# A change to a kernel

A Trainium2 kernel in raw Bass. Each change is traced through the code before it is run; then its result is given, and at the end why.

## The inputs

From the reference program:

~~~python
kernel_name = 'mk_sandwich_d1_jaxref_r4_c83c6a'
~~~

The reference program's inputs, by name, type and shape:

~~~text
L0_attn_x: float32 [1, 4096, 512]
L0_attn_A_log: float32 [512, 16]
L0_attn_D_skip: float32 [512]
L0_attn_W_x: float32 [512, 96]
L0_attn_W_dt: float32 [64, 512]
L0_attn_b_dt: float32 [512]
L0_ffn_gate_w: float32 [512, 8]
L0_ffn_w1: float32 [8, 512, 2048]
L0_ffn_b1: float32 [8, 2048]
L0_ffn_w2: float32 [8, 2048, 512]
L0_ffn_b2: float32 [8, 512]
L0_ffn_wd: float32 [8, 512, 32]
L0_ffn_wu: float32 [8, 32, 512]
L0_ffn_sw1: float32 [512, 2048]
L0_ffn_sb1: float32 [2048]
L0_ffn_sw2: float32 [2048, 512]
L0_ffn_sb2: float32 [512]
L0_ffn_swd: float32 [512, 32]
L0_ffn_swu: float32 [32, 512]
~~~

## The kernel

This version passes the check below. Parts that the changes do not touch are left out, as marked.

~~~python
from contextlib import ExitStack
import concourse.bass as bass
from concourse import mybir
F32 = mybir.dt.float32
F32R = mybir.dt.float32r
I32 = mybir.dt.int32
ALU = mybir.AluOpType
ACT = mybir.ActivationFunctionType
AXX = mybir.AxisListType.X
P = 128
T, D = 4096, 512
NS, RANK = 16, 64
DT = D // P
CH = 512
CT = CH // P
NCH = T // CH
NT = T // P
E, K = 8, 2
# ... lines 19 to 21 left out
FC = FF // P
EPS = 1e-5
TG, NG = 2, NS // 2
# ... lines 25 to 34 left out
def prepare(nc, sem, const, early, x, A_log, D_skip, W_x, W_dt, b_dt, dt_d, dtx_d, bc_d, xT_d):
    ident, A_neg, eps, Dg = const["ident"], const["A_neg"], const["eps"], const["Dg"]
    NX = RANK + 2 * NS
    XR = 3
    with ExitStack() as ctx:
        def sb(name, shape, dt=F32):
            return ctx.enter_context(nc.sbuf_tensor(name, shape, dt))
# ... lines 42 to 45 left out
        alog = sb("alog", [P, DT, NS])
        dsk = sb("dsk", [P, DT])
        half = sb("a_minus_half", [P, CT])
        xn, xnT = ring("xn", XR, [P, CT, D]), ring("xnT", XR, [P, DT, CH])
        st, mv = ring("st", 2, [P, CT, 6]), ring("mv", 2, [P, CT, 2])
        sd, rstd, nmr = sb("sd", [P, CT]), ring("rstd", 2, [P, CT]), ring("nmr", 2, [P, CT])
        xpT = ring("xpT", 2, [NX + 1, CH])
        u, w1, zu, lg = (sb(n, [P, DT, CH]) for n in ("a_u", "a_w1", "a_relu_u", "a_lg"))
        def under_X(name, shape):
            return ctx.enter_context(nc.sbuf_tensor(name, shape, F32, side="right"))
        under_X("a_over_X", [P, early["over_X"]])
        dt, dx = ([sb(f"{n}0", [P, DT, CH]), under_X(f"{n}1", [P, DT, CH])] for n in ("a_dt", "a_dx"))
        psT = [ctx.enter_context(nc.psum_tensor(f"a_psT{q}", [P, CH], F32)) for q in range(2)]
        psX = ctx.enter_context(nc.psum_tensor("a_psX", [P, CH], F32))
        psZ = ctx.enter_context(nc.psum_tensor("a_psZ", [P, DT, CH], F32))
# ... lines 61 to 78 left out
        def _(sp):
            def load(c):
                after(sp, s_xT, (c - XR + 1) * DT)
                sp.dma_start(xn[c % XR][:, :, :], x[c * CH:(c + 1) * CH, :].rearrange("(t p) d -> p t d", p=P))\
                    .then_inc(s_xin[c % XR], 16)
            def columns(a, c):
                return a[:, :, c * CH:(c + 1) * CH].rearrange("a p t -> p a t")
# ... lines 86 to 88 left out
            def store_bc(c):
                sp.wait_ge(s_xpT, c + 1)
                sp.dma_start(bc_d[:, c * CH:(c + 1) * CH], xpT[c % 2][RANK:NX, :]).then_inc(s_obc[c % 2], 16)
# ... lines 92 to 96 left out
            def load_first_tables(j):
                sp.wait_ge(s_obc[0], 16)
                load_table(sp, bc_d, early["Bt"], early["s_B"], 0, j, 0)
                load_table(sp, bc_d, early["Ct"], early["s_C"], NS, j, 0)
# ... lines 101 to 127 left out
        def _(pool):
# ... lines 129 to 135 left out
            for c in range(NCH):
# ... lines 137 to 140 left out
                nc.gpsimd.tensor_scalar(nmr[q][:, :], mv[q][:, :, 0], -1.0, None, ALU.mult).then_inc(s_neg, 1)
# ... lines 142 to 145 left out
                nc.gpsimd.tensor_tensor(nmr[q][:, :], nmr[q][:, :], rstd[q][:, :], ALU.mult).then_inc(s_nm, 1)
        @block.scalar
        def _(act):
# ... lines 149 to 155 left out
            nc.scalar.activation(A_neg[:, :, :], alog[:, :, :], ACT.Exp).then_inc(s_ea, 1)
            def evacuate(c):
                after(act, s_dx, c - XR + 1)
                after(act, s_oxT[c % XR], c // XR * 16)
                for d in range(DT):
                    act.wait_ge(s_xT, c * DT + d + 1)
                    nc.scalar.copy(xnT[c % XR][:, d, :], psT[d % 2][:, :]).then_inc(s_xnT, 1)
# ... lines 163 to 168 left out
            def decay(c):
                act.wait_ge(s_z, c + 1)
                after(act, s_zu, c)
                after(act, s_w1, c)
                nc.scalar.activation(u[:, :, :], psZ[:, :, :], ACT.Abs).then_inc(s_az, 1)
                act.wait_ge(s_az, c + 1)
                nc.scalar.activation(u[:, :, :], u[:, :, :], ACT.Exp, scale=-1.0).then_inc(s_u, 1)
            def project(c):
# ... lines 177 to 179 left out
                nc.scalar.copy(xpT[c % 2][0:NX, :], psX[0:NX, :]).then_inc(s_xpT, 1)
# ... lines 181 to 184 left out
            for i in steps(0, 4):
# ... lines 186 to 191 left out
                if 0 <= i - 2 < NCH:
                    decay(i - 2)
# ... lines 194 to 196 left out
        def _(dve):
# ... lines 198 to 218 left out
            def finish(c):
# ... lines 220 to 227 left out
                v.tensor_tensor(dx[q][:, :, :], dt[q][:, :, :], xnT[c % XR][:, :, :], ALU.mult).then_inc(s_dx, 1)
# ... lines 229 to 233 left out
            v.tensor_scalar(A_neg[:, :, :], A_neg[:, :, :], -1.0, None, ALU.mult).then_inc(s_A, 1)
            dve.wait_ge(s_ident, 1)
            dve.wait_ge(s_w, 64)
            for d in range(DT):
                v.tensor_scalar(Dg[:, d, :], ident[:, :], dsk[:, d:d + 1], None, ALU.mult).then_inc(s_Dg, 1)
# ... lines 239 to 264 left out
                for d in range(DT):
                    pe.wait_ge(s_xnT, c * DT + d + 1)
                    last = nc.tensor.matmul(psX[0:NX, :], wx[:, d, :], xnT[c % XR][:, d, :],
                                            start=(d == 0), stop=(d == DT - 1))
                last.then_inc(s_xp, 1)
            pe.wait_ge(s_ident, 1)
            pe.wait_ge(s_w, 64)
            pe.wait_ge(s_pad, 3)
            for i in steps(0, 3):
                if 0 <= i - 1 < NCH:
                    turn(i - 1)
                if 0 <= i - 2 < NCH:
                    step_size(i - 2)
                if 0 <= i - 1 < NCH:
                    project(i - 1)
def load_table(sp, bc_d, tiles, sems, base, j, c):
    src = bc_d[base + j * TG:base + (j + 1) * TG, c * CH:(c + 1) * CH]
    sp.dma_start(tiles[j][:, :, :], src.partition_broadcast(P)).then_inc(sems[j], 16)
def load_pass(sp, dt_d, dtx_d, early, s):
    c, d, q = s // DT, s % DT, s % 2
    cols = slice(c * CH, (c + 1) * CH)
    sp.dma_start(early["dts"][q][:, :], dt_d[d, :, cols]).then_inc(early["s_ld"][q], 16)
    sp.dma_start(early["dtx"][q][:, :], dtx_d[d, :, cols]).then_inc(early["s_ld"][q], 16)
def load_skip(sp, xT_d, early, s):
    c, d = s // DT, s % DT
    sp.dma_start(early["sk"][:, :], xT_d[d, :, c * CH:(c + 1) * CH]).then_inc(early["s_sk"], 16)
# ... lines 291 to 307 stand in the diff
END = (NCH + 1) * NU
SPLIT = 6
W1_RING, W2_RING, HB_RING, HH_RING = 3, 3, 8, 4
FEW = NU + FC + 21 * CT
def due(b, unit):
    return (b + 1) * NU + unit
def mix(nc, sem, const, early, x, dt_d, dtx_d, bc_d, xT_d, w, ws_d, lgT_d, x1_d, xt_d, sh_d):
    ident, A_neg, mv1, Dg = const["ident"], const["A_neg"], const["mv_x1"], const["Dg"]
    Bt, Ct, dts, dtx, sk = (early[n] for n in ("Bt", "Ct", "dts", "dtx", "sk"))
    s_ld, s_sk, s_B, s_C = (early[n] for n in ("s_ld", "s_sk", "s_B", "s_C"))
    PASSES, UNITS = NCH * DT, NCH * NU
    with ExitStack() as ctx:
        def sb(name, shape, dt=F32):
            return ctx.enter_context(nc.sbuf_tensor(name, shape, dt))
        def two(name, shape):
            return [sb(f"{name}{q}", shape) for q in range(2)]
        w1 = [sb(f"w1_{k}", [P, 2, DT, P], F32R) for k in range(W1_RING)]
        w2 = [sb(f"w2_{k}", [P, 2, D], F32R) for k in range(W2_RING)]
        hb = sb("hb", [P, HB_RING, CH])
        u = [sb(f"u{k}", [P, CH]) for k in range(U_RING)]
        pr = [sb(f"pr{k}", [P, CH]) for k in range(PR_RING)]
        ys = two("ys", [P, CT, D])
        xn = two("xn2_", [P, D])
        (Xh, Xl), (L1h, L1l), L2 = const["X"], const["L1"], const["L2"]
        hh, hl = sb("hhs", [P, HH_RING, CH], F32R), sb("hls", [P, HH_RING, CH], F32R)
        g0, hh0 = sb("g0", [P, CH]), sb("b_low_h", [L3, CH], F32R)
# ... lines 334 to 336 left out
        carry, b1T = few[:, 0:NU], few[:, NU:NU + FC]
        st, st2 = (few[:, NU + FC + i * 6 * CT:NU + FC + (i + 1) * 6 * CT].rearrange("p (t n) -> p t n", t=CT)
                   for i in range(2))
        mv = few[:, NU + FC + 12 * CT:NU + FC + 14 * CT].rearrange("p (t n) -> p t n", t=CT)
        sd, rstd, nmr, sd2, rstd2, nmr2, half = (
            few[:, NU + FC + (14 + i) * CT:NU + FC + (15 + i) * CT] for i in range(7))
        psA = [ctx.enter_context(nc.psum_tensor(f"b_psA{q}", [P, CH], F32)) for q in range(2)]
        psY = ctx.enter_context(nc.psum_tensor("b_psY", [P, CT, P], F32))
        psH = ctx.enter_context(nc.psum_tensor("b_psH", [P, CH], F32))
        psS = [ctx.enter_context(nc.psum_tensor(f"b_psS{t}", [P, D], F32)) for t in range(BT)]
        s_c0, s_half = sem("b_carry_zero"), sem("b_minus_half")
        s_dA, s_u, s_h, s_cd, s_pd, s_y, s_yc = (
            sem(f"b_{n}") for n in ("dA", "u", "h", "carry", "hC", "y_added", "pass_added"))
        s_ys, s_st, s_mv, s_sd, s_rs, s_nm, s_yn, s_st2, s_mv1, s_sd2, s_rs2, s_nm2 = (
            sem(f"b_{n}") for n in ("y_out", "stats", "meanvar", "var_eps", "rstd", "nmr", "normed", "stats2",
                                    "meanvar_x1", "var_eps2", "rstd2", "nmr2"))
        s_x1 = [sem(f"b_x1_{q}") for q in range(2)]
        s_tile = sem("b_last_tiles")
        s_first = sem("b_first_weights_in")
        s_neg, s_neg2 = sem("b_minus_mean"), sem("b_minus_mean2")
        s_out = sem("b_x1_stored")
        s_xn, s_T, s_xhi, s_xlo = (sem(f"b_{n}") for n in ("x_normed", "x_turned", "x_hi", "x_lo"))
        s_xt = [sem(f"b_xt_stored{q}") for q in range(2)]
        s_w1 = [sem(f"b_w1_loaded{k}") for k in range(W1_RING)]
        s_w2 = [sem(f"b_w2_loaded{k}") for k in range(W2_RING)]
        s_mm1, s_ev, s_g, s_h0a, s_h0, s_hh, s_hl, s_mm2, s_yev = (
            sem(f"b_{n}") for n in ("hidden", "hidden_out", "gelu", "low_rank_hi", "low_rank_h", "h_hi", "h_lo", "mm2",
                                    "shared_out"))
        s_lgs = sem("b_logits_stored")
        s_sh = [sem(f"b_sh_stored{t}") for t in range(BT)]
        s_bias, s_b02 = sem("b_biases_in"), sem("b_bias_scaled")
        s_wr = [sem(f"b_raw_w_in{k}") for k in range(4)]
        s_wh, s_wl = sem("b_w_hi"), sem("b_w_lo")
        s_whs, s_wls = ([sem(f"b_w_{n}_stored{q}") for q in range(2)] for n in ("hi", "lo"))
        s_stat, s_lhi, s_llo, s_l2 = (sem(f"b_{n}") for n in ("static_in", "low_hi", "low_lo", "low_up"))
        block = ctx.enter_context(nc.Block("mix"))
        wd_raw = ys[1][:, 0, 0:DT * LR].rearrange("p (a n) -> p a n", a=DT)
        gate_raw = ys[1][:, 1, 0:DT * E].rearrange("p (a n) -> p a n", a=DT)
# ... lines 375 to 380 stand in the diff
            for q in range(2):
                eng.wait_ge(s_whs[q], n // 2 * 16)
                eng.wait_ge(s_wls[q], n // 2 * 16)
        def loaded(eng, s):
            eng.wait_ge(s_ld[s % 2], (s // 2 + 1) * 32)
        def C_in(eng, g):
            if g % NU < NS:
                eng.wait_ge(s_C[g % NS // TG], (g // NU + 1) * 16)
        def C_of(g):
            return Ct[g % NS // TG][:, g % TG, :]
        def blocks(g):
            return range(max(0, (g - FIRST) // NU - 3), min(FB, (g - FIRST) // NU))
        def turned(g):
            return range(max(0, (g - FIRST) // NU - 1), min(FB + 1, (g - FIRST) // NU))
        def weight_index(b, j):
            return b * FC + j - 1
        def ups_done(n):
            return n // FC * J + n % FC + 2
        @block.sync
        def _(sp):
            def next_pass(s):
                after(sp, s_yc, s - 1)
                load_pass(sp, dt_d, dtx_d, early, s)
            def next_skip(s):
                after(sp, s_yc, s)
                load_skip(sp, xT_d, early, s)
            def used(c, j):
                return (c - 1) * NU + (DT - 1) * NS + (j + 1) * TG
# ... lines 409 to 411 left out
            def next_C(c, j):
                sp.wait_ge(s_pd, used(c, j))
                load_table(sp, bc_d, Ct, s_C, NS, j, c)
# ... lines 415 to 428 left out
            def rows(a, c, t):
                return a[c * CH + t * P:c * CH + (t + 1) * P, :]
            def store_x1(c):
                for o in range(2):
                    sp.wait_ge(s_x1[o], (c + 1) * 16)
                sp.dma_start(x1_d[c * CH:(c + 1) * CH, :].rearrange("(t p) d -> p t d", p=P), ys[c % 2][:, :, :])\
# ... lines 435 to 441 left out
            def store_logits(b):
                sp.wait_ge(s_ev, b * J + 1)
                sp.dma_start(lgT_d[:, b * CH:(b + 1) * CH], g0[L3:L3 + E, :]).then_inc(s_lgs, 16)
# ... lines 445 to 451 left out
            for g in range(END):
                c, k = g // NU, g % NU
# ... lines 454 to 465 left out
                if g % NS == 2 and 0 < g // NS < PASSES - 1:
                    next_pass(g // NS + 1)
                if g % NS == 4 and 0 < g // NS < PASSES:
                    next_skip(g // NS)
                for j in range(NG):
                    if c + 1 < NCH and k == B_FREE + 2 * j:
                        next_B(c + 1, j)
                    if 0 < g - C_FREE - 2 * j < UNITS - NU and (g - C_FREE - 2 * j) % NU == 0 or g == C_FREE + 2 * j:
                        next_C((g - C_FREE - 2 * j) // NU + 1, j)
                if c > 0:
                    if k == 16:
                        store_x1(c - 1)
                    if k in (20, 23, 29, 32):
                        store_xt(c - 1, (20, 23, 29, 32).index(k))
                for b in blocks(g):
                    for t in range(BT):
                        if due(b, OUT_AT) + 1 + t == g:
                            store_sh(b, t)
                for b in turned(g):
                    if due(b, UP_AT[0]) + 4 == g:
                        store_logits(b)
            sp.wait_ge(s_out, 16 * NCH)
            for q in range(2):
                sp.wait_ge(s_xt[q], (FB + 1) * BT // 2 * 16)
            for t in range(BT):
                sp.wait_ge(s_sh[t], FB * 16)
# ... lines 492 to 507 stand in the diff
                act.wait_ge(s_yc, s + 1)
                if d == 0 and c >= 2:
                    act.wait_ge(s_out, (c - 1) * 16)
                    act.wait_ge(s_xn, (c - 1) * BT)
                nc.scalar.copy(ys[c % 2][:, :, d * P:(d + 1) * P], psY[:, :, :]).then_inc(s_ys, 1)
            def norm(c, t):
                act.wait_ge(s_nm, c + 1)
                nc.scalar.activation(ys[c % 2][:, t, :], ys[c % 2][:, t, :], ACT.Identity, bias=nmr[:, t:t + 1],
                                     scale=rstd[:, t:t + 1]).then_inc(s_yn, 1)
            def norm_x1(b, t):
                act.wait_ge(s_nm2, b + 1)
                after(act, s_T, b * BT + t - 1)
                after(act, s_xt[t % 2], (b * (BT // 2) + t // 2) * 16)
                after(act, s_sh[2 + t % 2], (b - 1) * 16)
                nc.scalar.activation(xn[t % 2][:, :], ys[b % 2][:, t, :], ACT.Identity, bias=nmr2[:, t:t + 1],
                                     scale=rstd2[:, t:t + 1]).then_inc(s_xn, 1)
            def x_hi(b, t):
                if b == 0 and t == 0:
                    act.wait_ge(early["s_last"][0], NCH // 2 * 16)
                    act.wait_ge(early["s_last"][1], NCH // 2 * 16)
                act.wait_ge(s_T, b * BT + t + 1)
                after(act, s_mm1, b * J)
                nc.scalar.copy(Xh[:, :, t * P:(t + 1) * P], psH[:, :].rearrange("p (a b) -> p a b", a=DT))\
                    .then_inc(s_xhi, 1)
            def hidden_out(b, j):
                act.wait_ge(s_mm1, b * J + j + 1)
                if j == 0:
                    after(act, s_h0, b)
                    after(act, s_lgs, b * 16)
                    nc.scalar.copy(g0[0:L3 + E, :], psH[0:L3 + E, :]).then_inc(s_ev, 1)
                    return
                n = weight_index(b, j)
                after(act, s_hl, n - HB_RING + 1)
                if n < HB_RING:
                    act.wait_ge(s_wl, FC)
                    act.wait_ge(s_bias, 32)
                nc.scalar.activation(hb[:, n % HB_RING, :], psH[:, :], ACT.Identity,
                                     bias=b1T[:, j - 1:j]).then_inc(s_ev, 1)
            def gelus(b, q):
                act.wait_ge(s_ev, b * J + 4 * q + 5)
                if q == 0:
                    nc.scalar.activation(g0[0:L3, :], g0[0:L3, :], ACT.Gelu).then_inc(s_g, 1)
                for j in (4 * q + 1, 4 * q + 3):
                    k = weight_index(b, j) % HB_RING
                    nc.scalar.activation(hb[:, k:k + 2, :], hb[:, k:k + 2, :], ACT.Gelu).then_inc(s_g, 1)
            def low_rank_hi(b):
                act.wait_ge(s_g, b * 9 + 1)
                after(act, s_mm2, (b - 1) * J + 1)
                nc.scalar.copy(hh0[:, :], g0[0:L3, :]).then_inc(s_h0a, 1)
            def h_hi(b, j):
                n = weight_index(b, j)
                act.wait_ge(s_g, b * 9 + (j - 1) // 2 + 2)
                if n >= HH_RING:
                    act.wait_ge(s_mm2, ups_done(n + 1 - HH_RING))
                o, k = n % HH_RING, n % HB_RING
                if n < HH_RING:
                    split_done(act, FC)
                nc.scalar.copy(hh[:, o:o + 2, :], hb[:, k:k + 2, :]).then_inc(s_hh, 1)
# ... lines 566 to 571 stand in the diff
                after(act, s_wl, i - 1)
                nc.scalar.copy(halves(hh, i), raw_pair(i)).then_inc(s_wh, 1)
            def static_hi():
                act.wait_ge(s_stat, 5 * 16)
                nc.scalar.copy(L1h[:, :, 0:L3].rearrange("p a (g n) -> p a g n", g=3),
                               wd_raw.unsqueeze(2).to_broadcast([P, DT, 3, LR])).then_inc(s_lhi, 1)
                nc.scalar.copy(L1h[:, :, L3:L3 + E], gate_raw).then_inc(s_lhi, 1)
# ... lines 579 to 585 stand in the diff
                if g == NU:
                    act.wait_ge(s_bias, 32)
                    nc.scalar.mul(b2bc[:, :], b2bc[:, :], SHARE).then_inc(s_b02, 1)
                if g % SPLIT == 2 and g // SPLIT < FC:
                    split_hi(g // SPLIT)
                if n == 0 and 0 < s <= PASSES:
                    take(s - 1)
                if c > 0:
                    if k in (5, 6, 7, 8):
                        norm(c - 1, k - 5)
                    if k in (18, 21, 27, 30):
                        norm_x1(c - 1, (18, 21, 27, 30).index(k))
                for b in turned(g):
                    for t in range(BT):
                        if due(b, X_HI_AT[t]) == g:
                            x_hi(b, t)
                    if due(b, UP_AT[0]) + 2 == g:
# ... lines 603 to 609 stand in the diff
                            gelus(b, q)
                    if due(b, LOW_HI_AT) == g:
                        low_rank_hi(b)
                    for i in range(FC // 2):
                        if due(b, HI_AT[i]) == g:
                            h_hi(b, 2 * i + 1)
        @block.vector
        def _(dve):
# ... lines 618 to 635 stand in the diff
                nc.vector.bn_stats(st[:, t, :], ys[c % 2][:, t, :]).then_inc(s_st, 1)
            def aggregate(c):
                after(dve, s_nm, c)
                dve.wait_ge(s_st, (c + 1) * CT)
                for t in range(CT):
                    nc.vector.bn_aggr(mv[:, t, :], st[:, t, :]).then_inc(s_mv, 1)
            def stats_x1(c, t):
                dve.wait_ge(s_x1[t // 2], (c + 1) * 16)
                nc.vector.bn_stats(st2[:, t, :], ys[c % 2][:, t, :]).then_inc(s_st2, 1)
            def aggregate_x1(c):
                dve.wait_ge(s_st2, (c + 1) * CT)
                for t in range(CT):
                    nc.vector.bn_aggr(mv1[:, c * CT + t, :], st2[:, t, :]).then_inc(s_mv1, 1)
            def x_lo(b, t):
                dve.wait_ge(s_xhi, b * BT + t + 1)
                cols = slice(t * P, (t + 1) * P)
                nc.vector.tensor_tensor(Xl[:, :, cols], psH[:, :].rearrange("p (a b) -> p a b", a=DT),
                                        Xh[:, :, cols].bitcast(F32), ALU.subtract).then_inc(s_xlo, 1)
            def low_rank_lo(b):
                dve.wait_ge(s_h0a, b + 1)
                third = slice(2 * LR, L3)
                nc.vector.tensor_tensor(hh0[third, :], g0[third, :], hh0[third, :].bitcast(F32), ALU.subtract)\
                    .then_inc(s_h0, 1)
            def shared_out(b, t):
                if b < FB - 1:
                    dve.wait_ge(s_mm2, (b + 1) * J)
# ... lines 662 to 668 left out
                nc.vector.scalar_tensor_tensor(yst[t][:, :], psS[t][:, :], SHARE, b2bc[:, :], ALU.mult, ALU.add)\
# ... lines 670 to 675 left out
                                        L1h[:, :, 0:L3].rearrange("p a (g n) -> p a g n", g=3).bitcast(F32),
                                        ALU.subtract).then_inc(s_llo, 1)
                nc.vector.tensor_tensor(L1l[:, :, L3:L3 + E], gate_raw, L1h[:, :, L3:L3 + E].bitcast(F32),
                                        ALU.subtract).then_inc(s_llo, 1)
                nc.vector.tensor_tensor(L2[LR:2 * LR, :], wu_raw[LR:2 * LR, :], L2[LR:2 * LR, :].bitcast(F32),
                                        ALU.subtract).then_inc(s_l2, 1)
            for g in range(END):
                c, k = g // NU, g % NU
                if g == 10:
                    static_lo()
                for b in turned(g):
                    for t in range(BT):
                        if due(b, X_LO_AT[t]) == g:
                            x_lo(b, t)
                for b in blocks(g):
                    if due(b, OUT_AT) == g:
                        for t in range(BT):
                            shared_out(b, t)
                    if due(b, LOW_LO_AT) == g:
                        low_rank_lo(b)
                if c > 0 and k == 3:
                    for t in range(CT):
                        stats(c - 1, t)
                    aggregate(c - 1)
                if c > 0 and k == 16:
# ... lines 701 to 708 stand in the diff
            def drive(g):
                s, n = g // NS, g % NS
                if n == 0:
                    loaded(pool, s)
                if g % NU < NS:
                    pool.wait_ge(s_B[n // TG], (g // NU + 1) * 16)
                after(pool, s_h, g - U_RING + 1)
                nc.gpsimd.tensor_tensor(u[g % U_RING][:, :], dtx[s % 2][:, :], Bt[n // TG][:, n % TG, :], ALU.mult)\
                    .then_inc(s_u, 1)
            def h_lo(b, j):
                n = weight_index(b, j)
                pool.wait_ge(s_hh, n // 2 + 1)
                o, k = n % HH_RING, n % HB_RING
                if n < HH_RING:
                    split_done(pool, FC)
                nc.gpsimd.tensor_tensor(hl[:, o, :], hb[:, k, :], hh[:, o, :].bitcast(F32),
                                        ALU.subtract).then_inc(s_hl, 1)
            def inverse(c):
                pool.wait_ge(s_mv, (c + 1) * CT)
                after(pool, s_yn, c * CT)
                nc.gpsimd.tensor_scalar(sd[:, :], mv[:, :, 1], EPS, None, ALU.add).then_inc(s_sd, 1)
                nc.gpsimd.tensor_scalar(nmr[:, :], mv[:, :, 0], -1.0, None, ALU.mult).then_inc(s_neg, 1)
                pool.wait_ge(s_sd, c + 1)
                nc.gpsimd.tensor_tensor(rstd[:, :], sd[:, :], half[:, :], ALU.pow).then_inc(s_rs, 1)
                pool.wait_ge(s_neg, c + 1)
                pool.wait_ge(s_rs, c + 1)
                nc.gpsimd.tensor_tensor(nmr[:, :], nmr[:, :], rstd[:, :], ALU.mult).then_inc(s_nm, 1)
            def residual(c, o):
                pool.wait_ge(s_yn, c * CT + o + 2)
                nc.gpsimd.dma_start(ys[c % 2][:, o:o + 2, :],
                                    x[c * CH + o * P:c * CH + (o + 2) * P, :].rearrange("(t p) d -> p t d", p=P),
                                    accum_op=ALU.add).then_inc(s_x1[o // 2], 16)
            def inverse_x1(b):
# ... lines 742 to 745 left out
                nc.gpsimd.tensor_scalar(nmr2[:, :], mv1[:, rows, 0], -1.0, None, ALU.mult).then_inc(s_neg2, 1)
                pool.wait_ge(s_sd2, b + 1)
                nc.gpsimd.tensor_tensor(rstd2[:, :], sd2[:, :], half[:, :], ALU.pow).then_inc(s_rs2, 1)
                pool.wait_ge(s_neg2, b + 1)
                pool.wait_ge(s_rs2, b + 1)
                nc.gpsimd.tensor_tensor(nmr2[:, :], nmr2[:, :], rstd2[:, :], ALU.mult).then_inc(s_nm2, 1)
            def split_lo(i):
                pool.wait_ge(s_wh, i + 1)
                after(pool, s_wls[i % 2], i // 2 * 16)
                nc.gpsimd.tensor_tensor(halves(hl, i), raw_pair(i), halves(hh, i).bitcast(F32), ALU.subtract)\
                    .then_inc(s_wl, 1)
            def load_w1(n):
                k = n % W1_RING
                if n == 0:
                    split_done(pool, FC // 2)
                if n >= W1_RING:
                    pool.wait_ge(s_mm1, ups_done(n - W1_RING))
                nc.gpsimd.dma_start(w1[k][:, :, :, :].rearrange("p h a f -> p (h a f)"),
                                    ws_d[n % FC, :, :, :].rearrange("p h x -> p (h x)")).then_inc(s_w1[k], 16)
            def load_w2(n):
                k = n % W2_RING
                if n == 0:
                    split_done(pool, FC)
                if n >= W2_RING:
                    pool.wait_ge(s_mm2, ups_done(n - W2_RING))
                nc.gpsimd.dma_start(w2[k][:, :, :].rearrange("p h d -> p (h d)"),
                                    ws_d[FC + n % FC, :, :, :].rearrange("p h x -> p (h x)")).then_inc(s_w2[k], 16)
# ... lines 773 to 779 stand in the diff
                pool.wait_ge(s_pd, UNITS)
                for part, a in enumerate(const["weights"]["W1"]):
                    nc.gpsimd.dma_start(a[:, 0:AHEAD, :, :].rearrange("p j a f -> p j (a f)"),
                                        ws_d[0:AHEAD, :, part, :].rearrange("j p x -> p j x")).then_inc(s_first, 16)
            nc.gpsimd.memset(half[:, :], -0.5).then_inc(s_half, 1)
            pool.wait_ge(s_half, 1)
            for g in range(U_LEAD):
                drive(g)
            for g in range(END):
                c, k = g // NU, g % NU
                if g + U_LEAD < UNITS:
                    drive(g + U_LEAD)
                if g % SPLIT == 3 and g // SPLIT < FC:
                    split_lo(g // SPLIT)
                for b in blocks(g):
                    for i in range(FC // 2):
                        for o in range(2):
                            if due(b, LO_AT[i]) + o == g:
                                h_lo(b, 2 * i + 1 + o)
                if c > 0 and k == 4:
                    inverse(c - 1)
                if c > 0 and k in (8, 10):
                    residual(c - 1, k - 8)
                if 0 < c <= FB + 1 and k == 17:
                    inverse_x1(c - 1)
                if g == UNITS + 6:
                    load_first()
                for n in range(FB * FC):
                    if (free_w1(n) if n >= W1_RING else NU + 20 + 2 * n) == g:
                        load_w1(n)
                    if (free_w2(n) if n >= W2_RING else NU + 46 + 2 * n) == g:
# ... lines 811 to 813 left out
        def _(pe):
            def add(g):
                s, n = g // NS, g % NS
                if n == 0:
                    after(pe, s_ys, s)
                pe.wait_ge(s_pd, g + 1)
                for t in range(CT):
                    last = nc.tensor.matmul(psY[:, t, :], pr[g % PR_RING][:, t * P:(t + 1) * P], ident[:, :],
# ... lines 822 to 830 left out
            def turn(b, t):
                pe.wait_ge(s_xn, b * BT + t + 1)
                if t == 0:
                    after(pe, s_ev, b * J)
                else:
                    pe.wait_ge(s_xlo, b * BT + t)
                for d in range(DT):
                    last = nc.tensor.transpose(psH[:, d * P:(d + 1) * P], xn[t % 2][:, d * P:(d + 1) * P], ident[:, :])
                last.then_inc(s_T, 1)
            def up(b, j):
                if j == 0:
                    pe.wait_ge(s_xlo, (b + 1) * BT)
                    pe.wait_ge(s_llo, 2)
                    pe.wait_ge(s_l2, 1)
                    wh, wl = L1h, L1l
                else:
                    n = weight_index(b, j)
                    pe.wait_ge(s_ev, b * J + j)
                    pe.wait_ge(s_w1[n % W1_RING], (n // W1_RING + 1) * 16)
                    wh, wl = w1[n % W1_RING][:, 0, :, :], w1[n % W1_RING][:, 1, :, :]
                out = psH[0:L3 + E if j == 0 else P, :]
                for d in range(DT):
                    for i, (a, v) in enumerate(((wh, Xh), (wh, Xl), (wl, Xh))):
                        last = nc.tensor.matmul(out, a[:, d, :], v[:, d, :],
                                                start=(d == 0 and i == 0), stop=(d == DT - 1 and i == 2))
                last.then_inc(s_mm1, 1)
# ... lines 857 to 862 stand in the diff
                else:
                    n = weight_index(b, j)
                    pe.wait_ge(s_hl, n + 1)
                    pe.wait_ge(s_w2[n % W2_RING], (n // W2_RING + 1) * 16)
                    w2h, w2l = w2[n % W2_RING][:, 0, :], w2[n % W2_RING][:, 1, :]
                    for t in range(BT):
                        cols = slice(t * P, (t + 1) * P)
                        hi, lo = hh[:, n % HH_RING, cols], hl[:, n % HH_RING, cols]
                        for i, (a, v) in enumerate(((hi, w2h), (hi, w2l), (lo, w2h))):
                            last = nc.tensor.matmul(psS[t][:, :], a, v, start=False, stop=(j == FC and i == 2))
                        if b == FB - 1 and j == FC and t < BT - 1:
                            last.then_inc(s_tile, 1)
                last.then_inc(s_tile if b == FB - 1 and j == FC else s_mm2, 1)
            for g in range(END):
                if g < UNITS:
                    add(g)
                    if g % NS == NS - 1:
                        add_skip(g // NS)
                for b in turned(g):
                    for t in range(BT):
                        if due(b, T_AT[t]) == g:
                            turn(b, t)
                    if due(b, UP_AT[0]) == g:
                        up(b, 0)
                for b in blocks(g):
                    for j in range(J):
                        if j > 0 and due(b, UP_AT[j]) == g:
                            up(b, j)
                        if due(b, DOWN_AT[j]) == g:
# ... lines 892 to 918 left out
def expert_weights(nc):
    spent, whole = ExitStack(), ExitStack()
    def sb(name, shape, dt, where):
        return where.enter_context(nc.sbuf_tensor(name, shape, dt))
# ... lines 923 to 930 left out
def experts(nc, sem, const, w, ws_d, lgT_d, x1_d, xt_d, acc_d, w_d, out_d):
    ident, eps, mv1 = const["ident"], const["eps"], const["mv_x1"]
    wgt = const["wgt"]
    with ExitStack() as ctx:
        def sb(name, shape, dt=F32, where=ctx):
            return where.enter_context(nc.sbuf_tensor(name, shape, dt))
# ... lines 937 to 945 left out
        def pair_slot():
            q = len(pairs)
            pairs.append(tuple(sb(f"d_{n}{q}", [P, TG2, D], F32, spent) for n in ("y", "x1p")))
# ... lines 949 to 957 left out
        RB = sb("RB", [P, K, NT, E], F32, rt)
# ... lines 959 to 976 left out
        over_xa = [tuple(sb(f"d_{n}{q}", [P, TG2, D], F32, late_x) for n in ("y", "x1p")) for q in (2, 3)]
        over_xc = tuple(sb(f"d_{n}1", [P, TG2, D], F32, late_x) for n in ("y", "x1p"))
# ... lines 979 to 1091 left out
        def step_after(k, pair, row):
            steps = {}
            for g, (at_k, j) in enumerate(PAIR_AT):
                after_j = (at_k, j + 1) if j + 1 < J else (at_k + 1, 0)
# ... lines 1096 to 1102 left out
        def _(sp):
# ... lines 1104 to 1112 left out
            def load_pieces(s, wset):
                for j in range(J):
# ... lines 1115 to 1140 left out
            sp.wait_ge(s_mm1, (expert(E - 1, 0)["B"] + 1) * J)
# ... lines 1142 to 1145 left out
            for g in range(PAIRS):
# ... lines 1147 to 1150 left out
                if g == 5:
                    sp.wait_ge(s_mm1, (expert(E - 1, 1)["B"] + 1) * J)
# ... lines 1153 to 1158 left out
        def _(act):
            def convert(s, w_, used=None):
# ... lines 1161 to 1165 left out
                nc.scalar.copy(hi, view).then_inc(s_whi, 1)
            def convert_chunk(s, j, old=None):
                for w_ in pieces_of(j):
                    convert(s, w_, None if old is None else old["B"] * J + j + 1)
            def x_hi(at, xb, used, t):
# ... lines 1171 to 1173 left out
                nc.scalar.copy(X[xb][0][:, :, t * P:(t + 1) * P], psT[t % 2][:, :, :]).then_inc(s_xhi, 1)
# ... lines 1175 to 1198 left out
            def run(at, b1, nxt=None, wset=None, rest=None, extra=None, weigh=True, front=FRONT):
                G, n = at["B"] * J, at["n"]
                for j in range(J):
# ... lines 1202 to 1212 left out
                    if weigh and j in WEIGH_AT and WEIGH_AT.index(j) < n:
# ... lines 1214 to 1216 left out
                    if rest is not None and j in REST_AT:
                        convert_chunk(rest[0], J - TRAIL + REST_AT.index(j), rest[1])
# ... lines 1219 to 1221 left out
                if nxt and J - 1 in front:
                    x_hi(*nxt, front.index(J - 1))
            act.wait_ge(s_bt, 1)
            nc.scalar.copy(b1T[:, 0:E * FC], psT[0][:, 0, 0:E * FC]).then_inc(s_b1, 1)
            nc.scalar.copy(b1T[:, E * FC:], psT[0][:, 1, 0:FC]).then_inc(s_b1, 1)
            act.wait_ge(s_b1, 2)
            def exponentials():
                act.wait_ge(s_v, 2)
                nc.scalar.activation(lg[:, :, :], lg[:, :, :], ACT.Exp).then_inc(s_ex, 1)
            def store_weights():
                act.wait_ge(s_wT, 1)
                nc.scalar.copy(weight_rows, psT[1][0:K * NT, 0, :]).then_inc(s_wTc, 1)
# ... lines 1234 to 1248 left out
            def expert_blocks(e, last=False):
                def nxt(e_, k):
                    return (expert(e_, k), X_OF[k], (expert(e_, k)["B"] - 2) * J + 1)
                pass_gate(act, s_gelu, expert(e, 0)["B"] * J, g_act)
                nc.scalar.copy(b1e[:, :], b1T[:, bass.ds(e * FC, FC)]).then_inc(s_b1e, 1)
# ... lines 1254 to 1256 left out
                if last:
                    run(expert(e, 2), b1e, extra=step_after(2, norm_pair, norm_rows), weigh=False)
# ... lines 1259 to 1270 left out
        def _(pool):
# ... lines 1272 to 1361 left out
            def inverse(i, n):
# ... lines 1363 to 1366 left out
                nc.gpsimd.tensor_scalar(nm[:, q, 0:n], mv[:, q, 0:n, 0], -1.0, None, ALU.mult).then_inc(d_neg, 1)
# ... lines 1368 to 1371 left out
                nc.gpsimd.tensor_tensor(nm[:, q, 0:n], nm[:, q, 0:n], rs[:, q, 0:n], ALU.mult).then_inc(d_nm, 1)
            def gather_last(m):
                col = EB[1][0] + m
                pool.wait_ge(s_mm1, expert(E - 1, 2)["B"] * J + m + 2)
# ... lines 1376 to 1414 left out
        def _(dve):
# ... lines 1416 to 1420 left out
            def leave(at, t):
                dve.wait_ge(s_mm2, (at["B"] + 1) * J)
                dve.wait_ge(s_b2w, at["t0"] + t + 1)
                out, scale = y_out(at, t)
                nc.vector.scalar_tensor_tensor(out, psY[t][:, :], scale, out, ALU.mult, ALU.add).then_inc(s_yev, 1)
# ... lines 1426 to 1432 left out
            def run(at, nxt=None, wset=None, rest=None, extra=None, late=None, leaves=True, front=FRONT):
                G, n = at["B"] * J, at["n"]
                for j in range(J):
# ... lines 1436 to 1458 left out
                    if rest is not None and j in REST_AT:
                        lows(rest, J - TRAIL + REST_AT.index(j))
                if nxt and J - 1 in front:
                    x_lo(*nxt, front.index(J - 1))
# ... lines 1463 to 1479 left out
            def probabilities():
# ... lines 1481 to 1483 left out
                step(v.tensor_tensor(lg[:, :, :], lg[:, :, :], over_e(r8[:, :]), ALU.mult))
            def pick(k):
                step(v.tensor_reduce(wgt[:, k, :], lg[:, :, :], AXX, ALU.max))
                step(v.tensor_tensor(RB[:, k, :, :], lg[:, :, :], over_e(wgt[:, k, :]), ALU.is_equal))
                step(v.tensor_tensor(RB[:, k, :, :], RB[:, k, :, :], w8b, ALU.mult))
                step(v.tensor_reduce(mx[:, k, :], RB[:, k, :, :], AXX, ALU.max))
            def mark(k):
                step(v.tensor_tensor(OH[:, k, :, :], RB[:, k, :, :], over_e(mx[:, k, :]), ALU.is_equal))
                if k + 1 < K:
                    step(v.scalar_tensor_tensor(lg[:, :, :], OH[:, k, :, :], -2.0, lg[:, :, :], ALU.mult, ALU.add))
# ... lines 1494 to 1500 left out
            def sums():
                step(v.tensor_tensor_scan(RA[:, :, :, :].rearrange(flat), fresh, RB[:, :, :, :].rearrange(flat), 0.0,
                                          ALU.mult, ALU.add))
            def places():
# ... lines 1505 to 1508 left out
                step(v.tensor_tensor(RA_t, RA_t, OH_t, ALU.mult))
                step(v.tensor_reduce(pos[:, :, :], RA_t.rearrange("p k e t -> p k t e"), AXX, ALU.add))
            def table_rows():
                keep, row, far = (RB[:, 0, i * 8:(i + 1) * 8, :].rearrange("p (k a) e -> p k (a e)", k=K)
                                  for i in range(3))
                step(v.tensor_scalar(keep, pos[:, :, :], float(CAP), None, ALU.is_lt))
                step(v.tensor_tensor(wgt[:, :, :], wgt[:, :, :], keep, ALU.mult))
                for k in range(K):
                    step(v.tensor_scalar(row[:, k, :], mx[:, k, :], -float(SLOTS), float(E * SLOTS + k * CAP),
                                         ALU.mult, ALU.add))
                step(v.tensor_tensor(row, row, pos[:, :, :], ALU.add))
                step(v.tensor_scalar(far, keep, -float(E * SLOTS), float(E * SLOTS), ALU.mult, ALU.add))
# ... lines 1521 to 1546 left out
            def find_slots():
# ... lines 1548 to 1556 left out
                v.scalar_tensor_tensor(spare[:, :], slot_s[:, :], 0.0, spare[:, :], ALU.is_equal, ALU.mult).then_inc(s_slots, 1)
# ... lines 1558 to 1603 left out
            def fill_rows(m):
# ... lines 1605 to 1607 left out
                v.scalar_tensor_tensor(sums_of[m][:, :], b2bc[:, :], scale_of(m), sums_of[m][:, :], ALU.mult, ALU.add)\
                    .then_inc(d_fill, 1)
            def leave_rows(m):
                dve.wait_ge(d_done, m - BT + 1)
                dve.wait_ge(d_fill, m + 1)
                v.scalar_tensor_tensor(sums_of[m][:, :], psY[m - BT][:, :], scale_of(m), sums_of[m][:, :],
                                       ALU.mult, ALU.add).then_inc(d_fill, 1)
                dve.wait_ge(d_fill, LASTS + m - BT + 1)
            def scale_rows(m):
# ... lines 1617 to 1621 left out
                v.scalar_tensor_tensor(nm[:, q, 0:1], mv[:, q, 0:1, 0], -1.0, rs[:, q, 0:1], ALU.mult, ALU.mult)\
# ... lines 1623 to 1655 left out
        def _(pe):
# ... lines 1657 to 1670 left out
            def run(at, xb, s, lead=None, nxt=None, extra=None, final=False, front=FRONT):
                G, n = at["B"] * J, at["n"]
# ... lines 1673 to 1690 left out
                def down(j):
# ... lines 1692 to 1694 left out
                    for t in range(n):
# ... lines 1696 to 1702 left out
                        for i, (a, b) in enumerate(((hh, wh), (hh, wl), (hl, wh))):
                            last = nc.tensor.matmul(psY[t][:, :], a[j % 2][:, c], b,
                                                    start=False, stop=(j == J - 1 and i == 2))
                        if final and j == J - 1 and t < n - 1:
                            last.then_inc(d_done, 1)
                    last.then_inc(d_done if final and j == J - 1 else s_mm2, 1)
# ... lines 1709 to 1711 left out
                for j in range(J):
                    if j + 1 < J:
# ... lines 1714 to 1771 left out
def program(nc, a, out):
    with ExitStack() as ctx:
        def sem(name):
            return ctx.enter_context(nc.semaphore(name))
# ... lines 1776 to 1778 left out
        bc_d, xT_d = dram("bc_d", (2 * NS, T)), dram("xT_d", (DT, P, T))
# ... lines 1780 to 1788 left out
        with ExitStack() as scans:
            def tile(name, shape):
                return scans.enter_context(nc.sbuf_tensor(name, shape, F32))
            const["Dg"] = tile("skip_diagonal", [P, DT, P])
            kept, own = [], []
            early = dict(Bt=[tile(f"Bt{k}", [P, TG, CH]) for k in range(NG)],
                         Ct=[tile(f"Ct{k}", [P, TG, CH]) for k in range(NG)],
                         dts=[tile(f"dts{q}", [P, CH]) for q in range(2)],
                         dtx=[tile(f"dtxs{q}", [P, CH]) for q in range(2)], sk=tile("sks", [P, CH]))
# ... lines 1798 to 1812 left out
            def kept_tile(name, shape, dt=F32R, where=ctx):
                return where.enter_context(nc.sbuf_tensor(name, shape, dt, side="right"))
# ... lines 1815 to 1824 left out
            const["X"] = [kept_tile(f"X{h}", [P, DT, CH]) for h in "hl"]
# ... lines 1826 to 1842 left out
~~~

## The check

Each version is built for the chip and then run in the instruction-level simulator with its race detector on. The run must end, and the outputs must be finite and agree with the reference within bounds. A version can fail by a data race, a semaphore race, a deadlock, NaN or inf, wrong values, a read of memory that it has not written, or a refusal by the build. The simulator fills memory that was never written with NaN and refuses most reads of bytes that still belong to an earlier tile.

## Change 1, to the kernel above

~~~diff
--- before.py
+++ after.py
@@ -291,17 +291,19 @@
 NU = NS * DT
 U_RING, PR_RING = 6, 5
 U_LEAD = 5
+WIDE = 117
 J = FC + 1
 BT = 4
 FB = T // (BT * P) - 1
 L3 = 3 * LR
-T_AT, X_HI_AT, X_LO_AT = (24, 27, 31, 34), (25, 29, 32, 35), (27, 31, 34, 37)
+T_AT, X_HI_AT, X_LO_AT = (24, 28, 31, 34), (25, 29, 32, 35), (28, 31, 34, 37)
 UP_AT = tuple(37 + 3 * j for j in range(J))
+OUT_OF = tuple(3 if 9 <= j < FC else 2 for j in range(J))
 BURST_AT = (52, 64, 77, 90)
-HI_AT = (56, 58, 68, 74, 83, 88, 94, 101)
-LO_AT = (59, 62, 71, 77, 86, 93, 98, 104)
+HI_AT = (56, 58, 69, 76, 84, 91, 98, 105)
+LO_AT = (59, 62, 72, 79, 87, 94, 101, 108)
 LOW_HI_AT, LOW_LO_AT = 55, 58
-DOWN_AT = (59, 62, 65, 68, 71, 74, 78, 81, 84, 87, 90, 94, 97, 99, 102, 106, 112)
+DOWN_AT = tuple(59 + 59 * j // FC for j in range(J))
 OUT_AT = 119
 B_FREE, C_FREE = 45, 51
 FIRST = min(T_AT)
@@ -375,6 +377,10 @@
         wu_raw = ys[1][0:L3, 2, :]
         def raw_pair(i):
             return hb[:, i % 4 * 2:i % 4 * 2 + 2, :]
+        def bank(g):
+            if g < WIDE:
+                return (psA + psS[0:1])[g % 3]
+            return psA[(g - WIDE) % 2]
         def halves(a, i):
             return a[:, i % 2 * 2:i % 2 * 2 + 2, :]
         def split_done(eng, n):
@@ -492,16 +498,20 @@
             sp.wait_ge(s_lgs, (FB + 1) * 16)
         @block.scalar
         def _(act):
+            def keep(g):
+                k = g % NU
+                act.wait_ge(s_pd, g + 1)
+                nc.scalar.copy(carry[:, k:k + 1], bank(g)[:, CH - 1:CH]).then_inc(s_cd, 1)
             def decay(g):
-                s, n, old = g // NS, g % NS, g - 2
+                s, n, old = g // NS, g % NS, g - (3 if g < WIDE + 2 else 2)
                 if n == 0:
                     loaded(act, s)
+                if g == WIDE + 2:
+                    keep(old - 1)
                 if old >= 0:
-                    k = old % NU
-                    act.wait_ge(s_pd, old + 1)
-                    nc.scalar.copy(carry[:, k:k + 1], psA[g % 2][:, CH - 1:CH]).then_inc(s_cd, 1)
+                    keep(old)
                     act.wait_ge(s_cd, old + 1)
-                nc.scalar.activation(psA[g % 2][:, :], dts[s % 2][:, :], ACT.Exp,
+                nc.scalar.activation(bank(g)[:, :], dts[s % 2][:, :], ACT.Exp,
                                      scale=A_neg[:, s % DT, n:n + 1]).then_inc(s_dA, 1)
             def take(s):
                 c, d = s // DT, s % DT
@@ -566,6 +576,7 @@
             act.wait_ge(s_c0, 1)
             decay(0)
             decay(1)
+            decay(2)
             def split_hi(i):
                 act.wait_ge(s_wr[i % 4], (i // 4 + 1) * 32)
                 after(act, s_whs[i % 2], i // 2 * 16)
@@ -579,7 +590,9 @@
                 nc.scalar.copy(L2[:, :], wu_raw).then_inc(s_lhi, 1)
             for g in range(END):
                 s, n, c, k = g // NS, g % NS, g // NU, g % NU
-                if g + 2 < UNITS:
+                if g + 3 < WIDE + 2:
+                    decay(g + 3)
+                elif WIDE + 2 <= g + 2 < UNITS:
                     decay(g + 2)
                 if g == 6:
                     static_hi()
@@ -603,7 +616,7 @@
                         hidden_out(b, 0)
                 for b in blocks(g):
                     for j in range(1, J):
-                        if due(b, UP_AT[j]) + 2 == g:
+                        if due(b, UP_AT[j]) + OUT_OF[j] == g:
                             hidden_out(b, j)
                     for q in range(4):
                         if due(b, BURST_AT[q]) == g:
@@ -618,18 +631,18 @@
             nc.vector.memset(carry[:, :], 0.0).then_inc(s_c0, 1)
             dve.wait_ge(s_c0, 1)
             def recur(g):
-                k, q = g % NU, g % 2
+                k, a = g % NU, bank(g)
                 dve.wait_ge(s_dA, g + 1)
                 dve.wait_ge(s_u, g + 1)
                 if g >= NU:
                     dve.wait_ge(s_cd, g - NU + 1)
-                nc.vector.tensor_tensor_scan(psA[q][:, :], psA[q][:, :], u[g % U_RING][:, :],
+                nc.vector.tensor_tensor_scan(a[:, :], a[:, :], u[g % U_RING][:, :],
                                              carry[:, k:k + 1], ALU.mult, ALU.add).then_inc(s_h, 1)
             def weigh(g):
                 dve.wait_ge(s_h, g + 1)
                 after(dve, s_y, g - PR_RING + 1)
                 C_in(dve, g)
-                nc.vector.tensor_tensor(pr[g % PR_RING][:, :], psA[g % 2][:, :], C_of(g), ALU.mult)\
+                nc.vector.tensor_tensor(pr[g % PR_RING][:, :], bank(g)[:, :], C_of(g), ALU.mult)\
                     .then_inc(s_pd, 1)
             def stats(c, t):
                 dve.wait_ge(s_ys, (c + 1) * DT)
@@ -701,8 +714,14 @@
                     for t in range(CT):
                         stats_x1(c - 1, t)
                     aggregate_x1(c - 1)
-                if g < UNITS:
-                    recur(g)
+                if g <= WIDE:
+                    if g == 0:
+                        recur(0)
+                    recur(g + 1)
+                    weigh(g)
+                elif g < UNITS:
+                    if g > WIDE + 1:
+                        recur(g)
                     weigh(g)
         @block.gpsimd
         def _(pool):
@@ -773,7 +792,7 @@
             def free_w1(n):
                 return due((n - W1_RING) // FC, UP_AT[(n - W1_RING) % FC + 1]) + 4
             def free_w2(n):
-                return due((n - W2_RING) // FC, DOWN_AT[(n - W2_RING) % FC + 1]) + 4
+                return due((n - W2_RING) // FC, DOWN_AT[(n - W2_RING) % FC + 1]) + 3
             def load_first():
                 pool.wait_ge(s_yc, PASSES)
                 pool.wait_ge(s_u, UNITS)
@@ -857,6 +876,8 @@
             def down(b, j):
                 if j == 0:
                     after(pe, s_yev, b * BT)
+                    if b == 0:
+                        pe.wait_ge(s_cd, WIDE)
                     pe.wait_ge(s_h0, b + 1)
                     for t in range(BT):
                         last = nc.tensor.matmul(psS[t][:, :], hh0[:, t * P:(t + 1) * P], L2[:, :], start=True, stop=False)
~~~

### Trace

1. Hunks in order.
   - Constants: `WIDE = 117`, one later T and one later X_LO point, new `OUT_OF`, `HI_AT`, `LO_AT`, and `DOWN_AT` as a formula.
   - `bank(g)`: a ring of psA0, psA1, psS0 for g < 117, then psA alone.
   - ACT: `keep(g)` writes carry and raises s_cd. `decay` looks 3 back, later 2, with `decay(2)` in the prologue and a lead of 3, later 2.
   - ACT `hidden_out` moves by `OUT_OF[j]`.
   - DVE: `recur` and `weigh` use `bank(g)`, and recur runs one unit ahead.
   - Pool: `free_w2` is +3 instead of +4.
   - PE: `down(0, 0)` waits s_cd >= 117.

2. Sizes. NU = 64 and UNITS = 512. The old `DOWN_AT` has 17 entries, so J = 17 and FC = 16. FB = 7 and END = 576. psS0 is [P, D] = [128, 512] fp32, one bank, the same shape as psA. ACT and DVE may both read and write PSUM with fp32. `OUT_OF` has 17 entries.

3. Bank sequence at the switch: 114 psA0, 115 psA1, 116 psS0, 117 psA0, 118 psA1, 119 psA0, 120 psA1. Does each decay clear the right predecessor?
   - decay(117): old 114, psA0. decay(118): old 115, psA1.
   - decay(119): old = 117, psA0, preceded by `keep(old - 1)` = keep(116). decay(120): old 118, psA1.
   - Each waits `s_pd >= old + 1`, and then `s_cd >= old + 1` after the copy.
   - keep runs 0, 1, ..., 115, then 116 and 117, so s_cd is 118 when decay(119) waits for 118. No index is skipped or repeated.

4. ACT loop coverage. The prologue does 0, 1, 2. `g + 3 < 119` covers g = 0..115, giving decays 3..118. At g = 116 neither arm fires (118 < 119). `WIDE + 2 <= g + 2` starts at g = 117 with decay(119) and ends at g = 509 with decay(511). Every decay is issued once, in order, so `s_dA >= g + 1` names the right one.

5. DVE coverage. g = 0: recur(0), recur(1), weigh(0). g = 117: recur(118), weigh(117). g = 118: only weigh(118). g = 119: recur(119), weigh(119). All recurs are issued once, in order. weigh(g) waits `s_h >= g + 1`, which covers the same-engine read after write.

6. Can the lookahead deadlock? recur(g+1) at DVE unit g needs decay(g+1), issued at ACT unit g-2, whose keep needs weigh(g-2). That is already issued. At the switch, decay(119) needs s_pd 118 from DVE unit 117; recur(118) ahead of it needs decay(118), issued at ACT 115 behind keep(115). recur(119) comes after weigh(118). No cycle.

7. u ring. drive(g) waits s_h >= g-5, so recur(g-6) has read its slot. recur(g+1) needs u(g+1), issued in Pool unit g-4 or the prologue. dts: decay(32), now at ACT 29, needs next_pass(2), which SP issues at 18 after s_yc >= 1 (pass 0 added). PE reaches that at unit 15. take(s-1) at ACT 16s follows decay(16s+3), later decay(16s+2), which needs weigh(16s), which of PE waits only for add(16s-5). That closes the s_ys loop.

8. Carry. recur(g) for g >= 64 waits s_cd >= g-63, so keep(g-64) is done. keep(g) overwrites the column after s_pd g+1, so recur(g) has read it. The memset is covered by s_c0 on both engines.

9. psS0 against PE. Block 0's down(0) is at due(0, 59) = 64 + 59 = 123. `pe.wait_ge(s_cd, WIDE)` = 117 means keep(116) is complete, the last access to psS0, after its recur and weigh. ACT issues it at unit 117 with no dependence on PE 123. `start=True` then clears the bits and overwrites; the Trainium skill's PSUM page says engine writes do not touch them. The printed PE code uses psS only in `down`; lines 822 to 830 are left out.

10. Turning. T (24, 28, 31, 34), X_HI (25, 29, 32, 35), X_LO (28, 31, 34, 37). turn(b,1) at PE 28 waits s_xlo from DVE 28, where x_lo runs before recur/weigh and needs only ACT 25. turn 3 at 34 needs x_lo(2) at DVE 34, which needs x_hi(2) at ACT 32. up(0) at 37 needs x_lo(3) at DVE 37. norm_x1 t=3 at ACT 30 needs s_T for turn 1 at PE 28. All point backwards or to an earlier action of the same unit.

11. hidden_out. For j = 9..15 it is at UP + 3, the same unit in which PE issues up(j+1), which waits s_ev. ACT there waits, among others, for weigh(g), up(j) and h_lo(j-8), none of which needs up(j+1), so PE likely waits without a cycle. The last: UP_AT[16] = 85, out at 87, and turn(b+1,0) is at 88. Bursts: q=0 needs j=4 at 51 <= 52; q=1 j=8 at 63 <= 64; q=2 j=12 at 76 <= 77; q=3 j=16 at 87 <= 90.

12. hb ring of 8. j=9 at 67 needs h_lo j=1 at 59; j=13 at 79 needs j=5 at 72; j=15 at 85 needs j=7 at 79; j=16 at 87 needs j=8 at 80. The next block's j=1 at 106 needs j=9 at 87, and j=8 at 127 needs j=16 at 109. The waits enforce them, and the program order can satisfy them.

13. `DOWN_AT` computed: 59, 62, 66, 70, 73, 77, 81, 84, 88, 92, 95, 99, 103, 106, 110, 114, 118. h_hi pair i needs down 2i-2: 69 after 66, 76 after 73, 84 after 81, 91 after 88, 98 after 95, 105 after 103. Next block: 120 needs j=14 (110) and 122 needs ups_done(15) = 17, down 16 at 118. Each LO follows its HI by 3 or 4, and the downs follow the lows: j=5 77 after 72, j=7 84 after 79, j=15 114 after 108, j=16 118 after 109. h_lo's s_hh wait also protects hl.

14. shared_out at DVE 119 waits for PE's down(16) at 118. PE there needs s_pd 119 (issued), h_lo from Pool 109 and w2 for n=15, loaded at 106 + 3 = 109. The next down(0) at 123 waits s_yev. Block 6 leaves at 448 + 119 = 567, and its stores at 568..571 are below 576. Lines 662 to 668 are left out, but the DVE slot has not moved.

15. `free_w2` at DOWN + 3 still waits `s_mm2 >= ups_done(n-3)`, and that down was issued three PE units earlier. PE's needs from Pool at that point (h_lo, u) come earlier in Pool's stream. The reload precedes its use by 7 units or more: down 4 at 73 uses n=3, reloaded at 65.

16. Counters stay monotone across blocks: s_mm2 ends at 118 before 123, s_mm1 at 85 before 101, s_hl at 109 before 123, s_g at 90 before 116. low_rank_hi at 55, low_rank_lo at 58 and down(0) at 59 are in order.

17. Weighing. The riskiest new access is the scan's use of psS0, later PE's accumulator. It is closed by `pe.wait_ge(s_cd, WIDE)` together with the extra keep(116). The switch from three banks to two keeps every predecessor, and the new schedule has no backward need. No fault was found; what remains is unprinted lines. The forecast is a pass.

Verdict before the run: it passes the check (chance of passing: 91 in 100).

### Result

The version passed the check. It also gave the right result on a Trainium2 chip.

## Why change 1 passed

A near version deadlocked:

~~~text
DeadlockException: Deadlock detected!
simulate(): machine quiescent with 15 timeline(s) still parked — deadlock:
  Core 0: ACT waits for PE, PE waits for ACT.
  Core 0: ACT is stuck at I-2515 (EventSemaphore, just before kernel.py:540): b_x_turned (Sem150) is 4 and must be >= 5. PE I-12201 (Matmult, kernel.py:857) would add 1, but comes 3 instructions after I-12198, where PE is stuck; 27 more instructions would add to it.
  Core 0: PE is stuck at I-12198 (Matmult, kernel.py:857): b_hidden_out (Sem162) is 16 and must be >= 17. ACT I-2527 (Activation, kernel.py:554) would add 1, but comes 7 instructions after I-2515, where ACT is stuck; 103 more instructions would add to it.
[cut]
~~~

From that version to this one:

~~~diff
--- before.py
+++ after.py
@@ -297,7 +297,7 @@
 FB = T // (BT * P) - 1
 L3 = 3 * LR
-T_AT, X_HI_AT, X_LO_AT = (21, 24, 30, 33), (22, 25, 31, 34), (24, 28, 33, 36)
+T_AT, X_HI_AT, X_LO_AT = (24, 28, 31, 34), (25, 29, 32, 35), (28, 31, 34, 37)
 UP_AT = tuple(37 + 3 * j for j in range(J))
-OUT_OF = tuple(2 if j < 9 else 3 for j in range(J))
+OUT_OF = tuple(3 if 9 <= j < FC else 2 for j in range(J))
 BURST_AT = (52, 64, 77, 90)
 HI_AT = (56, 58, 69, 76, 84, 91, 98, 105)
~~~

The tightest place is the hand-over of psH between blocks. `turn(b, 0)` waits `after(pe, s_ev, b * J)`, so all 17 hidden copies of the previous block must be out.

Here `up(0, 16)` is at unit 64 + 85 = 149, `hidden_out(0, 16)` at 151 and `turn(1, 0)` at 128 + 24 = 152. `x_hi(1, 0)` follows at 153. The lines that keep it are `T_AT` starting at 24 and `X_HI_AT` at 25. `OUT_OF` giving 2 for j = 16 adds a unit of margin: a 3 would put the copy at 152, by the code still before `x_hi(1, 0)` at 153.

The near version started them at 21 and 22 and gave j = 16 a 3. ACT then met `x_hi(1, 0)` at 150, before `hidden_out(0, 16)` at 152. It waited for `b_x_turned` >= 5, while PE, at the transposes of `turn(1, 0)`, waited for `b_hidden_out` >= 17 and had 16. That is the cycle in the message.

By the code PE was also blocked on its own side. Both `turn(1, 0)` and `up(0, 16)` fell on 149, and the `turned(g)` loop runs first, so the matmuls feeding the 17th copy stood behind the wait. The message does not name this. An `OUT_OF` change alone would therefore not have helped (not run).

The new psS0 use is kept by `pe.wait_ge(s_cd, WIDE)`. The deciding rule, that a wait must not stand ahead of its own producer in queue order, follows from the code.

The trace in hindsight. The forecast was right. Step 11 decided it: last copy at 87, next turn at 88. It also gave the `up` at 85, but did not say that PE must issue this `up` before the next turn. Steps 3 to 6 close the bank switch and step 9 the hand-over of psS0.

Step 14 is false where it says "PE there needs s_pd 119 (issued)": `due(0, 118)` is 182, and `add(182)` waits for s_pd 183, given by `weigh(182)`, which DVE issues before `shared_out` at 183.

Steps 9 and 14 left unprinted lines open. The pass shows no fault from them in the simulator, and the chip run gave the right result.

To carry over. When per-unit schedule tables are moved, place the previous block's last producer and copy against the next block's first wait on each engine's queue, in absolute units. Where two fall on one unit, read which loop issues first.
